# A change to a kernel

A Trainium2 kernel in raw Bass for eight cores. Each change is traced through the code before it is run; then its result is given, and at the end why.

## The inputs

From the reference program:

~~~python
kernel_name = 'mk_sandwich_d1_jaxref_1024_bdba94'
def setup_inputs(seed: int = 0):
    np.random.seed(seed)
    _w = jnp.asarray
    def _L0_attn_setup():
        import jax, jax.numpy as jnp
        import numpy as np
        B, S, H = (8, 2048, 1024)
        key = jax.random.key(seed)
        k1, k2, k3 = jax.random.split(key, 3)
        x = jax.random.normal(k1, (B, S, H), dtype=jnp.float32)
        W_qkv = jax.random.normal(k2, (3 * H, H), dtype=jnp.float32) / np.sqrt(H)
        W_out = jax.random.normal(k3, (H, H), dtype=jnp.float32) / np.sqrt(H)
        return {'x': x, 'W_qkv': W_qkv, 'W_out': W_out}
    _L0_attn_in = _L0_attn_setup()
    def _L0_ffn_setup():
        import jax, jax.numpy as jnp
        import numpy as np
        NUM_EXPERTS = 8
        TOP_K = 2
        key = jax.random.key(seed)
        ks = jax.random.split(key, 4)
        B, S, H, F = (4, 4096, 1024, 4096)
        x = jax.random.normal(ks[0], (B, S, H), dtype=jnp.float32)
        router_w = jax.random.normal(ks[1], (H, NUM_EXPERTS), dtype=jnp.float32) * 0.02
        w1 = jax.random.normal(ks[2], (H, F), dtype=jnp.float32) * 0.02
        b1 = jnp.zeros((F,), dtype=jnp.float32)
        w2 = jax.random.normal(ks[3], (F, H), dtype=jnp.float32) * 0.02
        b2 = jnp.zeros((H,), dtype=jnp.float32)
        return {'x': x, 'router_w': router_w, 'w1': w1, 'b1': b1, 'w2': w2, 'b2': b2}
    _L0_ffn_in = _L0_ffn_setup()
    _d = {
        "L0_attn_x": _L0_attn_in["x"],
        "L0_attn_W_qkv": _L0_attn_in["W_qkv"],
        "L0_attn_W_out": _L0_attn_in["W_out"],
        "L0_ffn_router_w": _L0_ffn_in["router_w"],
        "L0_ffn_w1": _L0_ffn_in["w1"],
        "L0_ffn_b1": _L0_ffn_in["b1"],
        "L0_ffn_w2": _L0_ffn_in["w2"],
        "L0_ffn_b2": _L0_ffn_in["b2"],
    }
    _x0 = _d["L0_attn_x"]
    _d["L0_attn_x"] = jax.random.normal(jax.random.fold_in(jax.random.key(seed), 1), (4, 4096, 1024), dtype=_x0.dtype)
    del _x0
    return _d
~~~

## The kernel

This version passes the check below. Parts that the changes do not touch are left out, as marked.

~~~python
import numpy as np
import ml_dtypes
import concourse.bass as bass
import concourse.mybir as mybir
from concourse.bass_utils import run_bass_kernel_spmd
F32 = mybir.dt.float32
BF16 = mybir.dt.bfloat16
AF = mybir.ActivationFunctionType
ALU = mybir.AluOpType
AX = mybir.AxisListType.X
H = 1024
HC = 8
TQ = 2048
NQT = 16
# ... lines 15 to 19 left out
KB = 1024
RT = 20
NJ = 16
NG = 8
NS = 8
# ... lines 25 to 40 left out
def js(g):
    return JO0 if g == 0 else list(range(NJ))
def fpos(g, fc):
    return g * NFC + fcs(g).index(fc)
def pair_items():
    items = [("s", 8 * g + s) for g in range(2) for s in range(NS)]
    for g in range(1, NG - 1):
# ... lines 48 to 51 left out
        items += [("s", n + s) for s in range(5, NS)]
# ... lines 53 to 56 left out
def build_program():
    nc = bass.Bass("TRN2", target_bir_lowering=False)
    def dram(name, shape, dt, kind="ExternalInput"):
        return nc.dram_tensor(name, shape, dt, kind=kind).ap()
    xo = dram("xo", [TQ, H], F32)
    xr = dram("xr", [TQ, H], F32)
    wq = dram("wq", [H, H], F32)
    wk = dram("wk", [2, 4, 128, H], F32)
    wv = dram("wv", [H, H], F32)
    wo = dram("wo", [H, H], F32)
    w1 = dram("w1", [H, FF], F32)
    w2 = dram("w2", [FF, H], F32)
    b1r = dram("b1r", [128, 32], F32)
    b2t = dram("b2t", [128, H], F32)
# ... lines 71 to 77 stand in the diff
    nc.alloc_sbuf_tensor("arena", [128, 212800], mybir.dt.uint8)
    base = nc.sbuf_base - 212800
    def at(name, cols, dt, off):
        return nc.alloc_sbuf_tensor_at(name, [128, cols], dt,
                                       offset=base + off)
    R1, R2 = 0, 64 * KB
    T1, T2, AM, BM = 128 * KB, 144 * KB, 160 * KB, 176 * KB
    ST, QT, SM = 192 * KB, 196 * KB, 204 * KB
    xnT = at("xnT", HC * TKV, BF16, R1)
    xn = at("xn", NKT * H, BF16, R2)
    wqb = at("wqb", HC * H, BF16, T1)
    wkb = at("wkb", HC * H, BF16, T2)
    wqf = at("wqf", HC * H, F32, R1)
    wkf = at("wkf", HC * H, F32, R1 + 32 * KB)
# ... lines 92 to 112 stand in the diff
    x2T = at("x2T", HC * 512, BF16, QT)
    hx = [at("hxa", 8 * 1792, BF16, R1 + 48 * KB),
          at("hxb", 8 * 1792, BF16, AM)]
    wr = [at(f"wr{n}", 8 * 512, BF16, R2 + 16 * KB + n * 8 * KB)
          for n in range(6)]
    wx = [at(f"wx{n}", 8 * 512, BF16, R1 + n * 8 * KB) for n in range(4)]
    x2r = [at("x2r0", H, F32, R1 + 76 * KB), at("x2r1", H, F32, AM + 28 * KB)]
    x2l = [at(f"x2l{p}", H, F32, R1 + 32 * KB + p * 4 * KB) for p in range(2)]
    yt = [at(f"yt{k}", H, F32, T1 + k * 4 * KB) for k in range(4)]
    b2b = at("b2b", H, F32, ST)
    small = [SM]
    def sm(name, cols, dt=F32):
        t = at(name, cols, dt, small[0])
        small[0] += (cols * (4 if dt is F32 else 2) + 31) // 32 * 32
# ... lines 127 to 131 left out
    dg = at("dg", 256, BF16, small[0])
# ... lines 133 to 167 left out
    pAll = nc.alloc_psum_tensor("pAll", [128, 4096], F32)
    bank = [pAll[:, b * 512:(b + 1) * 512] for b in range(8)]
    pair = [pAll[:, b * 1024:(b + 1) * 1024] for b in range(4)]
    tbank = [pAll[:, b * 512:(b + 1) * 512].bitcast(BF16) for b in range(8)]
    by4 = lambda a: a.rearrange("p (c q) -> p c q", c=4)
    held = []
    def sem(name):
        s = nc.alloc_semaphore(name)
        held.append(s)
        return s
    def sems(name, n):
        return [sem(f"{name}{i}") for i in range(n)]
    id_in, b_in, rw_in = (sem(n) for n in ("id_in", "b_in", "rw_in"))
    wq_in = sems("wq_in", HC)
# ... lines 182 to 188 stand in the diff
    w1_in = sems("w1_in", 8)
    w2_in = sems("w2_in", 6)
    wx_in = sems("wx_in", 2)
    x2T_in = sem("x2T_in")
    x2r_in = sems("x2r_in", 2)
    y_out = sems("y_out", 4)
    yl_out = sem("yl_out")
    am_mm, xt_mm, q_mm, b_mm = (sem(n) for n in ("am_mm", "xt_mm", "q_mm",
                                                 "b_mm"))
    s_mm, ctx_mm, o_mm = sem("s_mm"), sem("ctx_mm"), sem("o_mm")
    mt_mm, mb_mm, zz_mm, tx_mm = (sem(n) for n in ("mt_mm", "mb_mm", "zz_mm",
                                                   "tx_mm"))
    f1_mm, rt_mm, f2_mm = sem("f1_mm"), sem("rt_mm"), sem("f2_mm")
    ws_v, hs_v, ev_v, yl_v = (sem(n) for n in ("ws_v", "hs_v", "ev_v",
                                               "yl_v"))
    wq_a, wq_v, wk_v, wk1_a, wk1_v = (sem(n) for n in (
        "wq_a", "wq_v", "wk_v", "wk1_a", "wk1_v"))
    const_v = sem("const_v")
    am_a, am_v, bm_a, bm_v = (sem(n) for n in ("am_a", "am_v", "bm_a", "bm_v"))
    xst_v, xag_v, xnm_v, xln_v, xln_a = (sem(n) for n in (
        "xst_v", "xag_v", "xnm_v", "xln_v", "xln_a"))
    xrs_a, xT_a, xT_v, q_a, q_v = (sem(n) for n in (
        "xrs_a", "xT_a", "xT_v", "q_a", "q_v"))
    mx_v, sb_v, exp_a, md_v = (sem(n) for n in ("mx_v", "sb_v", "exp_a",
                                                "md_v"))
    fs_v, fe_a, pb_v, z_g, ez_a = (sem(n) for n in ("fs_v", "fe_a", "pb_v",
                                                    "z_g", "ez_a"))
    cx_a, cx_v, tc_a = sem("cx_a"), sem("cx_v"), sem("tc_a")
    l1st_v, l1ag_v, l1rs_a, l1nm_v = (sem(n) for n in (
        "l1st_v", "l1ag_v", "l1rs_a", "l1nm_v"))
    l2st_v, l2ag_v, l2rs_a, l2nm_v = (sem(n) for n in (
        "l2st_v", "l2ag_v", "l2rs_a", "l2nm_v"))
    l1ve_v, l1rs_g, l2ve_v, l2rs_g = (sem(n) for n in (
        "l1ve_v", "l1rs_g", "l2ve_v", "l2rs_g"))
    xm_a, x2_v, xnb_a = sem("xm_a"), sem("x2_v"), sem("xnb_a")
    h1_a, rl_v, re_g, rc_v, s2_v = (sem(n) for n in ("h1_a", "rl_v", "re_g",
                                                     "rc_v", "s2_v"))
    yst_v, yag_v, yve_v, yrs_g, ynm_v, ym_a, y_v = (
        sem(n) for n in ("yst_v", "yag_v", "yve_v", "yrs_g", "ynm_v", "ym_a",
# ... lines 228 to 238 left out
    def wait_w2(e, g, b, h):
        if g == 3 and b >= 5:
            e.wait_ge(wx_in[b - 5], 32)
        else:
            e.wait_ge(w2_in[(7 * g + b) % 3 * 2 + h],
# ... lines 244 to 256 stand in the diff
        if t >= 12:
            return pair[(0, 1, 3, 2)[t - 12]]
        return pair[ITEMS.index(("o", t)) % 2]
    def x2_bank(t):
        return (5, 4, 6, 7)[t - 12] if t >= 12 else 5 + t % 2
# ... lines 262 to 270 stand in the diff
        return {11: (16,), 12: (17,), 13: (18, 19), 14: (20, 21, 22),
                15: (23, 24, 25)}.get(k, (k + 5,) if 3 <= k <= 10 else ())
    def normed(e, t):
        if t % 2 == 0:
            e.wait_ge(xln_v, t // 2 + 1)
# ... lines 276 to 287 stand in the diff
        else:
            e.wait_ge(x2_out, 16 * t)
            e.wait_ge(xnb_a, t)
        e.dma_start(xf[:, :], xo[t * 128:(t + 1) * 128, :]
                    ).then_inc(xf_in, 16)
    def store_x2(e, t):
        e.wait_ge(x2_v, t + 1)
# ... lines 295 to 301 stand in the diff
        e.dma_start(x2T[:, p * 2048:(p + 1) * 2048].rearrange(
            "p (k f) -> p k f", k=2),
            xts[2 * p:2 * p + 2].rearrange("k p f -> p k f")
            ).then_inc(x2T_in, 16)
    def load_x2T(e, g):
        e.wait_ge(xt_out, 16 * (4 * g + 4))
        e.wait_ge(f1_mm, NFC * g)
        e.wait_ge(rt_mm, g)
        e.dma_start(x2T[:, :].rearrange("p (k f) -> p k f", k=4),
                    xts[4 * g:4 * g + 4].rearrange("k p f -> p k f")
                    ).then_inc(x2T_in, 16)
    def load_wq(e, c):
        e.dma_start(wqf[:, c * H:(c + 1) * H],
# ... lines 315 to 319 left out
    def prog_sync(e):
        for cp in range(4):
            load_wk(e, 0, cp)
            load_wq(e, 2 * cp)
            load_wq(e, 2 * cp + 1)
        for cp in range(4):
# ... lines 326 to 336 stand in the diff
            a = 2 * g - 2
            if g + 2 < NG:
                load_q(e, g + 2)
            if g == NG - 1:
# ... lines 341 to 354 left out
        e.wait_ge(ctx_mm, 8 * NG)
        e.wait_ge(z_g, 16 * NG)
# ... lines 357 to 359 left out
        for g in range(4):
            if g + 1 < 4:
                load_x2T(e, g + 1)
            for f in range(4 * g, 4 * g + 4):
                t = tile_of(f)
                if f == NQT - 1:
# ... lines 366 to 375 left out
    def load_w2g(e, j):
        if j == 0:
            e.wait_ge(b_mm, 16)
        else:
            e.wait_ge(ws_out, 16 * j)
        e.dma_start(ws[:, 0:2 * H].rearrange("p (r o) -> p r o", r=2),
                    w2[j * 256:(j + 1) * 256, :].rearrange(
                        "(r p) o -> p r o", p=128)).then_inc(w2g_in, 16)
    def store_ws(e, j):
        e.wait_ge(ws_v, j + 1)
        e.dma_start(w2s[:, :, j * 512:(j + 1) * 512].rearrange(
            "b p f -> p b f"),
            ws[:, :].rearrange("p (b f) -> p b f", b=7)).then_inc(ws_out, 16)
    def load_w1(e, n):
# ... lines 390 to 396 stand in the diff
            e.dma_start(w1h[n][:, :].rearrange("p (k f) -> p k f", k=8),
                        w1[:, n * 512:(n + 1) * 512].rearrange(
                            "(k p) f -> p k f", p=128)).then_inc(w1_in[n], 16)
            return
        m, k = n // 2, n % 2 * 4
        e.dma_start(w1b[m][:, k * 1024:(k + 4) * 1024].rearrange(
            "p (k f) -> p k f", k=4),
            w1[k * 128:(k + 4) * 128, m * 1024:(m + 1) * 1024].rearrange(
                "(k p) f -> p k f", p=128)).then_inc(w1_in[n], 16)
    def load_w2(e, g, b, h):
# ... lines 407 to 414 left out
        if n < 3:
            e.wait_ge(ctx_mm, 8 * NG)
# ... lines 417 to 430 left out
    def load_x2r(e, f):
# ... lines 432 to 440 left out
        if f % 4 == 0:
            e.wait_ge(x2_out, 16 * NQT)
            e.wait_ge(ctx_mm, 8 * NG)
# ... lines 444 to 449 left out
    def load_keys(e, t, src):
        row = (t % NQT) * 128
# ... lines 452 to 455 left out
    def add_z(e, g, s):
# ... lines 457 to 459 left out
        if s == 0:
            if g:
                e.wait_ge(z_g, 16 * g)
            e.tensor_tensor(zl[:, :], lo, hi, ALU.add).then_inc(z_g, 1)
            return
        e.wait_ge(z_g, n - 1)
        e.tensor_tensor(zl[:, :], zl[:, :], lo, ALU.add).then_inc(z_g, 1)
        e.wait_ge(z_g, n)
        e.tensor_tensor(zl[:, :], zl[:, :], hi, ALU.add).then_inc(z_g, 1)
    def fold_z(e, g):
        e.wait_ge(z_g, 16 * g + 15)
        if g:
# ... lines 472 to 477 stand in the diff
            load_keys(e, t, xo if t < NQT else xr)
        e.dma_start(rwb[:, :], rwr[:, :]).then_inc(rw_in, 16)
        e.wait_ge(am_mm, 16)
        for src, dst in ((wv, wvb), (wo, wob)):
            for c in range(0, HC, 2):
                e.dma_start(
                    dst[:, c * H:(c + 2) * H].rearrange("p (c o) -> p c o",
                                                        c=2),
# ... lines 486 to 504 stand in the diff
                        load_w1(e, 2)
                        load_w1(e, 3)
                    if s == 3:
                        rstd1_g(e, 12)
                        load_w1(e, 4)
                        load_w1(e, 5)
                    if s == 5:
# ... lines 512 to 524 stand in the diff
        for g in range(4):
            f = 4 * g
            e.wait_ge(rl_v, g + 1)
            e.tensor_tensor(rex[:, :], ebase[:, :], rl[:, :],
# ... lines 529 to 563 left out
    def cast_wk_a(e, cp):
        dst, src = wk_half(1, cp)
        e.wait_ge(wk_in[4 + cp], 16)
        e.copy(dst, src).then_inc(wk1_a, 1)
# ... lines 568 to 571 left out
    def cast_wq_a(e, c):
        cols = slice(c * H, c * H + 512)
        e.wait_ge(wq_in[c], 16)
        e.copy(wqb[:, cols], wqf[:, cols]).then_inc(wq_a, 1)
# ... lines 576 to 595 left out
    def copy_xT_v(e, t):
        e.wait_ge(xt_mm, t + 1)
        e.tensor_copy(xnT[:, :].rearrange("p (c t) -> p c t", t=TKV)[
            :, :, t * 128:(t + 1) * 128],
# ... lines 600 to 610 stand in the diff
        e.wait_ge(am_mm, 8 * half + i + 1)
        e.tensor_scalar(am[:, i * H + half * 512:i * H + (half + 1) * 512],
                        bank[i], 0.03125, None, ALU.mult).then_inc(am_v, 1)
    def copy_bm_v(e, n):
        hc = n // 2
        e.wait_ge(b_mm, n + 1)
        e.tensor_copy(bm[:, hc * H + 512:(hc + 1) * H],
                      bank[B_BANK[n]]).then_inc(bm_v, 1)
    def seg_max(e, g, s):
# ... lines 620 to 627 stand in the diff
        if s:
            e.wait_ge(mx_v, n)
            e.tensor_tensor(maxima(g, s), maxima(g, s), maxima(g, s - 1),
                            ALU.max).then_inc(mx_v, 1)
    def seg_sub(e, g, s):
        pr = ITEMS.index(("s", 8 * g + s)) % 2
        e.wait_ge(mx_v, 15 * g + 2 * s + 1)
        e.tensor_tensor(by4(pair[pr]), by4(pair[pr]),
                        maxima(g, s).unsqueeze(1).to_broadcast([128, 4, 256]),
                        ALU.subtract).then_inc(sb_v, 1)
    def segment(e, g, s):
        seg_max(e, g, s)
        seg_sub(e, g, s)
    def group_max(e, g):
        e.wait_ge(mt_mm, g + 1)
        e.tensor_reduce(mq[:, :], tbank[4][:, 0:256].rearrange(
            "p (t l) -> p t l", t=2), AX, ALU.max).then_inc(md_v, 1)
        e.wait_ge(md_v, 2 * g + 1)
        if g:
            e.wait_ge(mb_mm, g)
# ... lines 648 to 669 stand in the diff
        e.wait_ge(ctx_mm, 8 * g + 8)
        if g:
            e.wait_ge(o_mm, 2 * g)
        e.tensor_copy(cxT[:, 1024:2048], pair[3]).then_inc(cx_v, 1)
# ... lines 674 to 698 left out
    def norm1_add(e, i):
        p = i % 2
        e.wait_ge(xm_a, i + 1)
        e.scalar_tensor_tensor(xf[:, :], z_pair(i), rs1[:, p:p + 1], xf[:, :],
                               ALU.mult, ALU.add).then_inc(x2_v, 1)
# ... lines 704 to 725 left out
    def router_v(e, g):
# ... lines 727 to 729 left out
        wide = lambda a: a.unsqueeze(2).to_broadcast([128, 4, 8])
        lg, ex = v4(rl[:, :]), v4(rex[:, :])
        logits = v4(bank[b][:, 0:32])
# ... lines 733 to 767 left out
    def sum_w2_v(e, j):
        b = [ws[:, k * 512:(k + 1) * 512] for k in range(7)]
        e.wait_ge(w2g_in, 16 * (j + 1))
        e.tensor_tensor(b[4], b[0], b[3], ALU.add)
        e.tensor_tensor(b[5], b[2], b[3], ALU.add)
        e.tensor_tensor(b[6], b[0], b[1], ALU.add)
        e.tensor_tensor(b[1], b[1], b[3], ALU.subtract)
        e.tensor_tensor(b[2], b[2], b[0], ALU.subtract).then_inc(ws_v, 1)
    def sum_h_v(e, g, j):
        c = j % 8 * 1792
        s = lambda n, m=1: hx[j // 8][:, c + n * 256:c + (n + m) * 256]
        two = lambda a: a.rearrange("p (s t) -> p s t", s=2)
        e.wait_ge(h1_a, fpos(g, 2 * j + 1) + 1)
        e.tensor_tensor(two(s(4, 2)), two(s(0, 2)),
                        s(3).unsqueeze(1).to_broadcast([128, 2, 256]),
                        ALU.add)
        e.tensor_tensor(s(6), s(0), s(2), ALU.add).then_inc(hs_v, 1)
        e.wait_ge(hs_v, 2 * (g * NJ + js(g).index(j)) + 1)
        a11_a22 = hx[j // 8][:, c:c + 1024].rearrange(
            "p (s t) -> p s t", s=4)[:, 0:4:3]
        e.tensor_tensor(two(s(1, 2)), two(s(1, 2)), a11_a22,
                        ALU.subtract).then_inc(hs_v, 1)
    def gather_v(e, g, b, p):
        n = nth(g, b, p)
        z = bank[4 + n % 4]
        top, low = yt[p], yt[2 + p]
        lo, hi = slice(0, 512), slice(512, 1024)
        e.wait_ge(f2_mm, 2 * n + 2)
        if b == 0:
            if g == 0 and p == 0:
                e.wait_ge(b_in, 32)
                e.wait_ge(x2_out, 16 * NQT)
                e.wait_ge(xt_out, 16 * NQT)
            if g:
                e.wait_ge(y_out[2 + p], 16 * g)
            e.tensor_tensor(low[:, hi], z, b2b[:, hi],
                            ALU.add).then_inc(ev_v, 1)
        elif b == 1:
            e.tensor_tensor(low[:, lo], z, b2b[:, lo],
                            ALU.add).then_inc(ev_v, 1)
        elif b == 2:
# ... lines 809 to 814 left out
        elif b == 3:
# ... lines 816 to 819 left out
        elif b == 4:
# ... lines 821 to 824 left out
        elif b == 5:
# ... lines 826 to 832 left out
    def stats_y(e, g, b, p):
        k = (p, 2 + p)[b in (3, 6)]
        half = b in (2, 6)
        s = k * 12 + half * 6
# ... lines 837 to 843 stand in the diff
        e.wait_ge(yst_v, 8 * g + 4 + f % 4 + 1)
        e.bn_aggr(mvy[:, 2 * k:2 * k + 2],
                  sty[:, k * 12:k * 12 + 12]).then_inc(yag_v, 1)
        e.wait_ge(yag_v, f + 1)
        e.wait_ge(s2_v, g + 1)
# ... lines 849 to 854 stand in the diff
        e.wait_ge(ynm_v, 2 * f + 1)
        e.scalar_tensor_tensor(nmy[:, one], mvy[:, 2 * k:2 * k + 1], -1.0,
                               sr[:, one], ALU.mult,
                               ALU.mult).then_inc(ynm_v, 1)
    def finish_y(e, f):
        k = tile_of(f) % 4
        o = yt[k][:, :]
        e.wait_ge(ym_a, f + 1)
        e.scalar_tensor_tensor(o, o, sr[:, k:k + 1], residual(f)[:, :],
                               ALU.mult, ALU.add).then_inc(y_v, 1)
    def finish_last_v(e):
        f, k = NQT - 1, 3
# ... lines 867 to 878 left out
    def second_layer_v(e, g):
# ... lines 880 to 891 left out
        scale_y(e, f)
        gather_v(e, g, 6, 0)
        stats_y(e, g, 6, 0)
        scale_y(e, f + 1)
        finish_y(e, f)
# ... lines 897 to 900 left out
        scale_y(e, f + 2)
        finish_y(e, f + 1)
        gather_v(e, g, 6, 1)
        stats_y(e, g, 6, 1)
        if g < 3:
            scale_y(e, f + 3)
# ... lines 907 to 914 stand in the diff
        e.memset(eps[:, :], 1e-5).then_inc(const_v, 1)
        e.memset(mhalf[:, :], -0.5).then_inc(const_v, 1)
        e.memset(ebase[:, :], 2.718281828459045).then_inc(const_v, 1)
# ... lines 918 to 951 left out
        for s in range(6):
            segment(e, 0, s)
        copy_bm_v(e, 1)
        copy_bm_v(e, 3)
        segment(e, 0, 6)
        copy_bm_v(e, 5)
        segment(e, 0, 7)
        copy_bm_v(e, 7)
# ... lines 960 to 1033 stand in the diff
            norm1_shift(e, i)
            norm1_add(e, i)
            norm2_stats(e, i)
            norm2_shift(e, i)
        copy_ctx_v(e, g)
        for i in (14, 15):
            norm1_stats(e, i)
            norm1_shift(e, i)
            norm1_add(e, i)
# ... lines 1043 to 1066 left out
    def copy_xT(e, t):
        e.wait_ge(xt_mm, t + 1)
        e.copy(xnT[:, :].rearrange("p (c t) -> p c t", t=TKV)[
            :, :, t * 128:(t + 1) * 128],
            tbank[t if t < 4 else 4 + t % 4].rearrange(
# ... lines 1072 to 1081 stand in the diff
    def copy_am_a(e, half, i):
        e.wait_ge(am_mm, 8 * half + i + 1)
        e.mul(am[:, i * H + half * 512:i * H + (half + 1) * 512],
              bank[i], 0.03125).then_inc(am_a, 1)
    def copy_bm_a(e, n):
        hc = n // 2
        e.wait_ge(b_mm, n + 1)
        e.copy(bm[:, hc * H:hc * H + 512],
               bank[B_BANK[n]]).then_inc(bm_a, 1)
    def seg_exp(e, g, s):
# ... lines 1092 to 1102 stand in the diff
            m = n - 10
# ... lines 1104 to 1112 stand in the diff
        if g:
            e.wait_ge(o_mm, 2 * g)
        e.copy(cxT[:, 0:1024], pair[2]).then_inc(cx_a, 1)
    def square_z(e, g):
        q = g % 2 * 2
        e.wait_ge(zz_mm, g + 1)
        if g == NG - 1:
            e.wait_ge(l1ve_v, 2)
        e.activation(ez[:, q:q + 2], z_sums(g).rearrange(
            "p (t k) -> p t k", k=2)[:, :, 0], AF.Square,
# ... lines 1123 to 1131 stand in the diff
        r = rs1[:, p:p + 1]
        e.wait_ge(l1ag_v, i + 1)
        e.wait_ge(ez_a, i // 2 + 1)
        e.activation(r, mv1[:, 2 * p + 1:2 * p + 2], AF.Ln,
# ... lines 1136 to 1138 left out
    def norm1_a(e, i):
        p = i % 2
        e.wait_ge(l1nm_v, i + 1)
        e.wait_ge(xf_in, 16 * (i + 1))
# ... lines 1143 to 1149 left out
                     bias=eps[:, 0:1]).then_inc(l2rs_a, 1)
        e.wait_ge(l2rs_a, 2 * i + 1)
        e.activation(r, r, AF.Exp, scale=-0.5).then_inc(l2rs_a, 1)
    def norm2_a(e, i):
# ... lines 1154 to 1160 stand in the diff
    def gelu(e, g, fc):
        n = fpos(g, fc)
        b = (n + g + (n - g * NFC >= RT)) % 4
        e.wait_ge(f1_mm, n + 1)
        if n == 0:
            e.wait_ge(b_in, 16)
            e.wait_ge(s_mm, 8 * NG)
        if g == 0 and fc == 8:
            e.wait_ge(ctx_mm, 8 * NG)
        if g == 0 and fc == 16:
            e.wait_ge(o_mm, NQT)
            e.wait_ge(z_g, 16 * NG)
# ... lines 1173 to 1175 left out
        e.activation(hx[fc // 16][:, c:c + 512],
                     bank[b], AF.Gelu_apprx_tanh,
# ... lines 1178 to 1185 left out
    def finish_last_a(e):
        f, t, k = NQT - 1, NQT - 1, 3
# ... lines 1188 to 1194 left out
    def prog_scalar(e):
# ... lines 1196 to 1223 left out
        store_q(e, 3)
# ... lines 1225 to 1230 left out
        copy_bm_a(e, 2)
        seg_exp(e, 0, 6)
        copy_bm_a(e, 4)
        seg_exp(e, 0, 7)
# ... lines 1235 to 1259 stand in the diff
            seg_exp(e, g + 1, 2)
            norm2_rstd(e, a)
            norm2_a(e, a)
            seg_exp(e, g + 1, 3)
# ... lines 1264 to 1266 left out
            seg_exp(e, g + 1, 5)
            norm2_rstd(e, a + 1)
            norm2_a(e, a + 1)
            seg_exp(e, g + 1, 6)
# ... lines 1271 to 1281 stand in the diff
            norm1_a(e, i)
            norm2_a(e, i)
        copy_ctx_a(e, g)
        square_z(e, g)
# ... lines 1286 to 1295 stand in the diff
        norm1_a(e, 15)
        for n in range(13, 16):
            gelu(e, 0, FC0[n])
        norm2_a(e, 15)
        for n in range(16, 18):
            gelu(e, 0, FC0[n])
        copy_x2T(e, 14)
        for n in range(18, 20):
            gelu(e, 0, FC0[n])
        copy_x2T(e, 15)
# ... lines 1306 to 1319 left out
    def transpose_x(e, t):
# ... lines 1321 to 1324 left out
        elif t < 8:
            e.wait_ge((am_a, am_v)[t % 2], 8)
        elif t - 4 in BY_V:
# ... lines 1328 to 1330 left out
        for j in range(HC):
            ins = e.transpose(tbank[b][:, j * 128:(j + 1) * 128],
# ... lines 1333 to 1335 left out
    def project_q(e, g, j):
# ... lines 1337 to 1346 left out
        for i in range(HC):
            ins = e.matmul(
                bank[b], am[:, i * H + j * 128:i * H + (j + 1) * 128],
# ... lines 1350 to 1352 left out
    def form_b4(e):
        wait_keys(e, NKT - 1)
        for c in range(HC):
            if c % 2 == 0:
                e.wait_ge(vo_in[c // 2], 32)
            for n in range(4):
                hc, half = n // 2, n % 2
                ins = e.matmul(bank[B_BANK[n]],
# ... lines 1361 to 1366 left out
    def form_b(e, n):
# ... lines 1368 to 1370 left out
        for c in range(HC):
            ins = e.matmul(bank[B_BANK[n]],
# ... lines 1373 to 1381 left out
            e.wait_ge(q_v, 8)
            return
        was, m = ITEMS[r - 2]
        e.wait_ge(exp_a if was == "s" else x2_v, m + 1)
# ... lines 1386 to 1393 stand in the diff
        for c in range(4):
            k = (4 * s + c) * 128
            for j in range(HC):
                ins = e.matmul(z[:, c * 256:(c + 1) * 256],
                               xnT[:, j * TKV + k:j * TKV + k + 128],
                               qt[g % 2][:, j * 256:(j + 1) * 256],
                               start=j == 0, stop=j == HC - 1)
        ins.then_inc(s_mm, 1)
    def spread_max(e, g):
        e.wait_ge(mx_v, 15 * (g + 1))
        if g == 0:
            e.wait_ge(bm_v, 4)
        else:
            e.wait_ge(cx_a, g)
        for t in range(2):
            ins = e.transpose(tbank[4][:, t * 128:(t + 1) * 128],
                              maxima(g, NS - 1)[:, t * 128:(t + 1) * 128],
                              ident[:, :])
        ins.then_inc(mt_mm, 1)
    def share_max(e, g):
        e.wait_ge(md_v, 2 * g + 2)
        e.matmul(bank[4][:, 128:384], ones[:, :], dg[:, :], start=True,
                 stop=True).then_inc(mb_mm, 1)
    def sum_z(e, g):
        e.wait_ge(z_g, 16 * g + 16)
        if g == NG - 1:
            e.wait_ge(cx_a, NG)
        else:
            e.wait_ge(cx_v, g + 1)
        for t in range(2):
            ins = e.matmul(z_sums(g)[:, 2 * t:2 * t + 2],
                           zb[:, t * 128:(t + 1) * 128], ones[:, 0:2],
                           start=True, stop=True)
        ins.then_inc(zz_mm, 1)
# ... lines 1428 to 1439 stand in the diff
                e.wait_ge(tc_a, 2 * g - 2)
        for c in range(4):
            kb = 4 * s + c
            for h in range(HC):
                ins = e.matmul(
                    bank[4 + h // 2][:, h % 2 * 256:(h % 2 + 1) * 256],
# ... lines 1446 to 1450 left out
    def out_proj(e, t):
# ... lines 1452 to 1455 left out
        elif t < 14:
            e.wait_ge(h1_a, 2 * (t - 11))
        elif t == 15:
            e.wait_ge(ez_a, NG)
            e.wait_ge(tc_a, 14)
# ... lines 1461 to 1469 left out
    def transpose_x2(e, t):
# ... lines 1471 to 1473 left out
        elif t == 12:
            e.wait_ge(cx_a, NG)
        elif t == 13:
            e.wait_ge(ez_a, NG)
        else:
            e.wait_ge(x2_v, 15)
        for j in range(HC):
            ins = e.transpose(tbank[x2_bank(t)][:, j * 128:(j + 1) * 128],
                              xnb[t % 2][:, j * 128:(j + 1) * 128],
                              ident[:, :])
        ins.then_inc(tx_mm, 1)
    def ffn1(e, g, fc):
# ... lines 1486 to 1496 left out
        if n < 4:
            e.wait_ge(exp_a, 8 * NG - 1 + n // 2)
        elif n < 8:
# ... lines 1500 to 1502 left out
        for j in range(HC):
# ... lines 1504 to 1509 left out
            ins = e.matmul(bank[b].rearrange("p (k t) -> p k t", k=4), w,
# ... lines 1511 to 1520 left out
    def router(e, g):
# ... lines 1522 to 1525 left out
        for k in range(4):
            for j in range(HC):
                ins = e.matmul(
                    bank[n % 4][:, k * 8:(k + 1) * 8],
# ... lines 1530 to 1532 left out
    def ffn2(e, g, b, p):
        n = nth(g, b, p)
        if g == 0 and b == 0 and p == 0:
            e.wait_ge(tc_a, NQT)
            e.wait_ge(x2_v, NQT)
# ... lines 1538 to 1541 left out
        if b == 2 and p == 0:
            e.wait_ge(hs_v, 2 * NJ * (g + 1))
        mixed = g == 0 and b == 0 and p == 0
        for k, j in enumerate(js(0) if mixed else range(NJ)):
# ... lines 1546 to 1550 left out
            ins = e.matmul(bank[4 + n % 4], hx[j // 8][:, c:c + 128],
                           w2_half(g, b, j // 8)[:, j % 8 * 512:
                                                 (j % 8 + 1) * 512],
                           start=k == 0, stop=k == NJ - 1)
            if mixed and k == NJ - 1:
# ... lines 1556 to 1558 left out
    def prog_tensor(e):
        for c in range(HC):
            e.wait_ge(wk_v, c // 2 + 1)
            for i in range(HC):
# ... lines 1563 to 1566 left out
                ins = e.matmul(bank[i],
# ... lines 1568 to 1572 left out
        for c in range(4):
            e.wait_ge((wk1_v, wk1_a)[c // 2], 1)
            for i in range(HC):
                if c == 0:
                    e.wait_ge((am_a, am_v)[i % 2], i // 2 + 1)
                e.matmul(bank[i],
# ... lines 1579 to 1581 left out
        for i in range(HC):
            for c in range(4, HC):
                if i == 0 and c % 2 == 0:
                    e.wait_ge((wk1_v, wk1_a)[c // 2 - 2], 2)
                ins = e.matmul(bank[i],
# ... lines 1587 to 1604 left out
        for s in range(4):
            scores(e, 0, s)
# ... lines 1607 to 1609 left out
        scores(e, 0, 4)
        scores(e, 0, 5)
        form_b4(e)
        scores(e, 0, 6)
        form_b(e, 4)
        form_b(e, 5)
        scores(e, 0, 7)
        for n in range(6, 10):
            form_b(e, n)
        spread_max(e, 0)
        form_b(e, 10)
        form_b(e, 11)
# ... lines 1622 to 1639 stand in the diff
                context(e, g, s)
                if s == 3:
                    out_proj(e, a + 1)
                elif s < 3:
                    scores(e, g + 1, s + 2)
                elif s < 7:
                    scores(e, g + 1, s + 1)
        g = NG - 1
# ... lines 1648 to 1664 stand in the diff
        sum_z(e, g)
        out_proj(e, 14)
        ffn1(e, 0, FC0[6])
        ffn1(e, 0, FC0[7])
# ... lines 1669 to 1740 left out
~~~

## The check

Each version is built for the chip and then run in the instruction-level simulator with its race detector on. The run must end, and the outputs must be finite and agree with the reference within bounds. A version can fail by a data race, a semaphore race, a deadlock, NaN or inf, wrong values, a read of memory that it has not written, or a refusal by the build. The simulator fills memory that was never written with NaN and refuses most reads of bytes that still belong to an earlier tile.

## Change 1, to the kernel above

~~~diff
--- before.py
+++ after.py
@@ -71,7 +71,7 @@
     rwr = dram("rwr", [128, 64], F32)
     idb = dram("idb", [128, 128], BF16)
     y = dram("y", [TQ, H], F32, "ExternalOutput")
-    qs = dram("qs", [NG, 128, 2 * H], BF16, "Internal")
+    qs = dram("qs", [NG - 2, 128, 2 * H], BF16, "Internal")
     w2s = dram("w2s", [7, 128, NJ * 512], BF16, "Internal")
     x2s = dram("x2s", [NQT, 128, H], F32, "Internal")
     xts = dram("xts", [NQT, 128, H], BF16, "Internal")
@@ -92,21 +92,21 @@
     wvb = at("wvb", HC * H, BF16, T1)
     wob = at("wob", HC * H, BF16, T2)
     am = at("am", HC * H, BF16, AM)
-    qst = [at(f"qst{p}", 4 * H, BF16, BM + p * 8 * KB) for p in range(3)]
+    qst = [at(f"qst{g}", 4 * H, BF16, off) for g, off in enumerate(
+        (QT, BM + 8 * KB, BM, BM + 8 * KB))]
     bm = at("bm", HC * H, BF16, AM)
-    pT = [at(f"pT{n}", 1024, BF16, BM + (n + 6) % 10 * 2 * KB)
+    pT = [at(f"pT{n}", 1024, BF16, BM + n * 2 * KB)
           for n in range(10)]
-    pd = [at(f"pd{n}", 512, F32, BM + (n + 6) % 10 * 2 * KB)
-          for n in range(10)]
+    ps = [at(f"ps{n}", 512, F32, BM + n * 2 * KB) for n in range(10)]
     qt = [at(f"qt{p}", 2 * H, BF16, QT + p * 4 * KB) for p in range(2)]
     mxs = [at(f"mxs{p}", NS * 256, BF16, off)
-           for p, off in enumerate((T2 + 8 * KB, T1, BM + 8 * KB))]
+           for p, off in enumerate((T2 + 8 * KB, T1, ST))]
     cxT = at("cxT", 2 * H, BF16, T1 + 4 * KB)
     xf = at("xf", H, F32, T1 + 8 * KB)
     xnb = [at(f"xnb{p}", H, BF16, T1 + 12 * KB + p * 2 * KB) for p in range(2)]
     ws = at("ws", 7 * 512, BF16, T2)
     zl = at("zl", 512, F32, T2 + 12 * KB)
-    x2t = at("x2t", H, BF16, T2 + 14 * KB)
+    pd = at("pd", 512, F32, T2 + 14 * KB)
     w1h = [at(f"w1h{n}", HC * 512, BF16, T2 + n * 8 * KB) for n in range(2)]
     w1b = [None] + [at(f"w1b{n}", HC * 1024, BF16, R1 + (n - 1) * 16 * KB)
                     for n in range(1, 4)]
@@ -182,7 +182,7 @@
     wk_in = sems("wk_in", 8)
     x_in = sems("x_in", 16)
     vo_in = sems("vo_in", 4)
-    q_out = sems("q_out", 4)
+    q_out = sems("q_out", 3)
     q_in = sems("q_in", 2)
     xf_in, x2_out, xt_out = sem("xf_in"), sem("x2_out"), sem("xt_out")
     w2g_in, ws_out = sem("w2g_in"), sem("ws_out")
@@ -244,13 +244,13 @@
                       16 * ((7 * g + b) // 3 + 1))
     def slot(g, s):
         return pT[(8 * g + s) % 10]
-    def maxima(g, s):
+    def maxima(g, s, k=1):
         m = mxs[2 if g == 0 else g % 2]
-        return m[:, s * 256:(s + 1) * 256]
-    def differences(g, s):
+        return m[:, s * 256:(s + k) * 256]
+    def differences(g, f):
         if g == 0:
-            return bank[7][:, 0:256]
-        return pd[(8 * (g + 1) + 1) % 10][:, s % 2 * 256:(s % 2 + 1) * 256]
+            return bank[7]
+        return (pd, ps[(8 * (g + 1) + 1) % 10])[f % 2][:, :]
     def z_sums(g):
         return bank[7 if g < NG - 1 else 4][:, 384:388]
     def z_pair(t):
@@ -262,9 +262,9 @@
     def store_q(e, g):
         e.wait_ge(q_a, 6 * g + 6)
         e.wait_ge(q_v, 2 * g + 2)
-        e.dma_start(qs[2 * g:2 * g + 2].rearrange("k p f -> p k f"),
-                    qst[g % 3][:, :].rearrange("p (k f) -> p k f", k=2)
-                    ).then_inc(q_out[g], 16)
+        e.dma_start(qs[2 * g - 2:2 * g].rearrange("k p f -> p k f"),
+                    qst[g][:, :].rearrange("p (k f) -> p k f", k=2)
+                    ).then_inc(q_out[g - 1], 16)
     def x_slot(k):
         if k in (1, 2):
             return (2 * k + 2, 2 * k + 3)
@@ -276,12 +276,9 @@
         else:
             e.wait_ge(xln_a, t // 2 + 1)
     def load_q(e, g):
-        e.wait_ge(q_out[g // 2], 16)
-        if g == 0:
-            e.wait_ge(q_out[2], 16)
-        if g >= 2:
-            e.wait_ge(s_mm, 8 * (g - 1))
-        e.dma_start(qt[g % 2][:, :], qs[g]).then_inc(q_in[g % 2], 16)
+        e.wait_ge(q_out[g // 2 - 1], 16)
+        e.wait_ge(s_mm, 8 * (g - 1))
+        e.dma_start(qt[g % 2][:, :], qs[g - 2]).then_inc(q_in[g % 2], 16)
     def load_x(e, t):
         if t == 0:
             e.wait_ge(b_mm, 16)
@@ -295,7 +292,7 @@
         e.dma_start(x2s[t], xf[:, :]).then_inc(x2_out, 16)
     def store_xT(e, t):
         e.wait_ge(tc_a, t + 1)
-        e.dma_start(xts[t], x2t[:, :]).then_inc(xt_out, 16)
+        e.dma_start(xts[t], xnb[t % 2][:, :]).then_inc(xt_out, 16)
     def load_x2T0(e, p):
         e.wait_ge(xt_out, 16 * (2 * p + 2))
         e.wait_ge(s_mm, 8 * (NG - 1) + 8 * p)
@@ -326,11 +323,8 @@
             load_wk(e, 1, cp)
         e.dma_start(ident[:, :], idb[:, :]).then_inc(id_in, 16)
         e.dma_start(b1f[:, :], b1r[:, :]).then_inc(b_in, 16)
-        store_q(e, 0)
         store_q(e, 1)
-        load_q(e, 1)
         store_q(e, 2)
-        load_q(e, 0)
         load_x(e, 0)
         load_q(e, 2)
         for g in range(1, NG):
@@ -390,7 +384,7 @@
         if n == 0:
             e.wait_ge(ws_out, 16 * NJ)
         elif n == 1:
-            e.wait_ge(xt_out, 16 * NQT)
+            e.wait_ge(z_g, 16 * NG)
         else:
             e.wait_ge(s_mm, 8 * NG)
         if n < 2:
@@ -472,6 +466,14 @@
             e.wait_ge(zz_mm, g)
         e.tensor_tensor(zb[:, :], zl[:, 0:256], zl[:, 256:512],
                         ALU.add).then_inc(z_g, 1)
+    def stores_after(g, s):
+        if g == 0 and s == NS - 1:
+            return range(4)
+        if 1 <= g <= 6:
+            n = 4 + 2 * (g - 1) + (g > 1)
+            return {3: (n,), 5: (n + 1,) if g < 6 else (),
+                    7: (n + 2,) if g == 1 else ()}.get(s, ())
+        return ()
     def prog_gpsimd(e):
         e.wait_ge(wq_in[HC - 1], 16)
         for t in range(NKT):
@@ -486,19 +488,16 @@
                     src[c * 128:(c + 2) * 128, :].rearrange(
                         "(c p) o -> p c o", p=128)).then_inc(vo_in[c // 2], 16)
         load_w2g(e, 0)
-        j = 0
         for g in range(NG):
             for s in range(NS):
                 add_z(e, g, s)
                 if s == NS - 1:
                     fold_z(e, g)
-                if 1 <= g <= 5 and s in (1, 4, 7) or g == 6 and s == 1:
-                    store_ws(e, j)
-                    j += 1
-                if 1 <= j < NJ and s in (0, 2, 5) and g <= 6:
-                    if 3 * (g - 1) + (s + 2) // 3 == j:
-                        load_w2g(e, j)
-                if g == NG - 2 and s == 3:
+                for k in stores_after(g, s):
+                    store_ws(e, k)
+                    if k + 1 < NJ:
+                        load_w2g(e, k + 1)
+                if g == NG - 2 and s == 4:
                     load_w1(e, 0)
                 if g == NG - 1:
                     if s == 0:
@@ -512,13 +511,13 @@
                         rstd2_g(e, 12)
                         load_w1(e, 6)
                         load_w1(e, 7)
+        load_w1(e, 1)
         rstd1_g(e, 13)
         rstd2_g(e, 13)
         for n in range(4):
             e.wait_ge(f1_mm, 7 + 2 * n)
             load_w2(e, 0, n // 2, n % 2)
             (rstd1_g, rstd2_g)[n % 2](e, 14 + n // 2)
-        load_w1(e, 1)
         for n in range(4, 6):
             e.wait_ge(f1_mm, 14 + 2 * n)
             load_w2(e, 0, n // 2, n % 2)
@@ -600,11 +599,11 @@
             tbank[t if t < 4 else 4 + t % 4].rearrange("p (c t) -> p c t", c=HC)).then_inc(xT_v, 1)
     def copy_q_v(e, g, j):
         if g >= 3 and j == 1:
-            e.wait_ge(q_out[g - 3], 16)
+            e.wait_ge(q_out[0], 16)
         b = j % 4
         e.wait_ge(q_mm, g * HC + j + 1)
         e.tensor_copy(
-            qst[g % 3][:, :].rearrange("p (k j t) -> p k j t", k=2,
+            qst[g][:, :].rearrange("p (k j t) -> p k j t", k=2,
                                        j=HC)[:, :, j],
             bank[b].rearrange("p (k t) -> p k t", k=2)).then_inc(q_v, 1)
     def copy_am_v(e, half, i):
@@ -620,8 +619,6 @@
         n = 15 * g + 2 * s
         pr = ITEMS.index(("s", 8 * g + s)) % 2
         e.wait_ge(s_mm, 8 * g + s + 1)
-        if g == 0 and s == 0:
-            e.wait_ge(q_out[1], 16)
         e.tensor_reduce(maxima(g, s),
                         pair[pr].rearrange("p (c q) -> p q c", c=4), AX,
                         ALU.max).then_inc(mx_v, 1)
@@ -648,22 +645,24 @@
         e.tensor_scalar(dg[:, 0:128], ident[:, :], mq[:, 0:1], None, ALU.mult)
         e.tensor_scalar(dg[:, 128:256], ident[:, :], mq[:, 1:2], None,
                         ALU.mult).then_inc(md_v, 1)
-    def factor_sub(e, g, s):
-        n = 8 * g + s
+    def factor_sub(e, g, f):
+        two = lambda a: a.rearrange("p (s q) -> p s q", s=2)
         e.wait_ge(mb_mm, g + 1)
-        if g and s == 0:
+        if g and f == 1:
             e.wait_ge(z_g, 16 * g - 1)
-        if g == 0 and s:
-            e.wait_ge(fe_a, s)
-        elif s >= 2:
-            e.wait_ge(fe_a, n - 1)
-        e.tensor_tensor(differences(g, s), maxima(g, s), bank[4][:, 128:384],
+        if g == 0 and f:
+            e.wait_ge(fe_a, f)
+        elif f >= 2:
+            e.wait_ge(fe_a, 4 * g + f - 1)
+        e.tensor_tensor(two(differences(g, f)), two(maxima(g, 2 * f, 2)),
+                        bank[4][:, 128:384].unsqueeze(1).to_broadcast(
+                            [128, 2, 256]),
                         ALU.subtract).then_inc(fs_v, 1)
     def scale_p(e, g, s):
         n = 8 * g + s
         o = by4(slot(g, s))
         e.wait_ge(exp_a, n + 1)
-        e.wait_ge(fe_a, n + 1)
+        e.wait_ge(fe_a, n // 2 + 1)
         e.tensor_tensor(o, o, maxima(g, s).unsqueeze(1).to_broadcast(
             [128, 4, 256]), ALU.mult).then_inc(pb_v, 1)
     def copy_ctx_v(e, g):
@@ -837,7 +836,7 @@
         e.wait_ge(ev_v, nth(g, b, p) + 1)
         e.bn_stats(sty[:, s:s + 6], yt[k][:, half * 512:(half + 1) * 512]
                    ).then_inc(yst_v, 1)
-    def scale_y(e, f):
+    def scale_y(e, f, between=None):
         g, k = f // 4, tile_of(f) % 4
         q = g % 2 * 4 + k
         one = slice(k, k + 1)
@@ -849,6 +848,8 @@
         e.tensor_scalar(vey[:, one], mvy[:, 2 * k + 1:2 * k + 2],
                         s2[:, q:q + 1], 1e-5, ALU.mult,
                         ALU.add).then_inc(yve_v, 1)
+        if between is not None:
+            finish_y(e, between)
         e.wait_ge(yrs_g, f + 1)
         e.tensor_scalar(sr[:, one], rsy[:, one], sc[:, q:q + 1], None,
                         ALU.mult).then_inc(ynm_v, 1)
@@ -907,8 +908,7 @@
             finish_y(e, f + 2)
             finish_y(e, f + 3)
         else:
-            finish_y(e, f + 2)
-            scale_y(e, f + 3)
+            scale_y(e, f + 3, f + 2)
             finish_last_v(e)
     def prog_vector(e):
         e.memset(ones[:, :], 1.0).then_inc(const_v, 1)
@@ -960,74 +960,73 @@
         copy_bm_v(e, 9)
         group_max(e, 0)
         copy_bm_v(e, 11)
-        for s in range(4):
-            factor_sub(e, 0, s)
-        scale_p(e, 0, 0)
+        for f in range(3):
+            factor_sub(e, 0, f)
         copy_bm_v(e, 13)
-        for s in range(4, NS):
-            factor_sub(e, 0, s)
-        scale_p(e, 0, 1)
+        factor_sub(e, 0, 3)
+        for s in range(3):
+            scale_p(e, 0, s)
         copy_bm_v(e, 15)
-        for s in range(2, NS):
+        for s in range(3, NS):
             scale_p(e, 0, s)
+        j = 0
         for s in range(NS):
             segment(e, 1, s)
-        j = 0
+            if s % 2:
+                sum_w2_v(e, j)
+                j += 1
         for g in range(1, NG - 1):
             a = 2 * g - 2
             copy_ctx_v(e, g - 1)
             group_max(e, g)
             segment(e, g + 1, 0)
-            for s in range(4):
-                factor_sub(e, g, s)
+            factor_sub(e, g, 0)
+            factor_sub(e, g, 1)
             scale_p(e, g, 0)
-            for s in range(4, NS):
-                factor_sub(e, g, s)
+            factor_sub(e, g, 2)
+            factor_sub(e, g, 3)
             norm1_stats(e, a)
             seg_max(e, g + 1, 1)
             norm1_shift(e, a)
             seg_sub(e, g + 1, 1)
             norm1_add(e, a)
             scale_p(e, g, 1)
-            if j < NJ:
-                sum_w2_v(e, j)
-                j += 1
             segment(e, g + 1, 2)
             norm2_stats(e, a)
             scale_p(e, g, 2)
             norm2_shift(e, a)
             segment(e, g + 1, 3)
             scale_p(e, g, 3)
+            sum_w2_v(e, j)
+            j += 1
             segment(e, g + 1, 4)
             scale_p(e, g, 4)
             norm1_stats(e, a + 1)
             scale_p(e, g, 5)
             norm1_shift(e, a + 1)
-            if j < NJ:
+            segment(e, g + 1, 5)
+            norm1_add(e, a + 1)
+            if g < 6:
                 sum_w2_v(e, j)
                 j += 1
-            norm1_add(e, a + 1)
-            segment(e, g + 1, 5)
             norm2_stats(e, a + 1)
             scale_p(e, g, 6)
             norm2_shift(e, a + 1)
             segment(e, g + 1, 6)
             scale_p(e, g, 7)
-            if j < NJ:
+            if g == 1:
                 sum_w2_v(e, j)
                 j += 1
             segment(e, g + 1, 7)
         g = NG - 1
         copy_ctx_v(e, g - 1)
         group_max(e, g)
-        for s in range(4):
-            factor_sub(e, g, s)
+        factor_sub(e, g, 0)
+        factor_sub(e, g, 1)
         scale_p(e, g, 0)
-        for s in range(4, NS):
-            factor_sub(e, g, s)
-        for s in range(1, 5):
-            scale_p(e, g, s)
-        for s in range(5, NS):
+        factor_sub(e, g, 2)
+        factor_sub(e, g, 3)
+        for s in range(1, NS):
             scale_p(e, g, s)
         for i in (12, 13):
             norm1_stats(e, i)
@@ -1072,10 +1071,10 @@
                 "p (c t) -> p c t", c=HC)).then_inc(xT_a, 1)
     def copy_q_a(e, g, j):
         if g >= 3 and j == 0:
-            e.wait_ge(q_out[g - 3], 16)
+            e.wait_ge(q_out[0], 16)
         b = j % 4
         e.wait_ge(q_mm, g * HC + j + 1)
-        e.copy(qst[g % 3][:, :].rearrange("p (k j t) -> p k j t", k=2,
+        e.copy(qst[g][:, :].rearrange("p (k j t) -> p k j t", k=2,
                                           j=HC)[:, :, j],
                bank[b].rearrange("p (k t) -> p k t",
                                  k=2)).then_inc(q_a, 1)
@@ -1092,11 +1091,11 @@
         n = 8 * g + s
         pr = ITEMS.index(("s", n)) % 2
         e.wait_ge(sb_v, n + 1)
-        if n == 2:
-            e.wait_ge(q_out[2], 16)
+        if n == 0:
+            e.wait_ge(q_out[1], 16)
         if n == 4:
             e.wait_ge(q_out[0], 16)
-            e.wait_ge(q_out[3], 16)
+            e.wait_ge(q_out[2], 16)
         if n in (8, 9):
             e.wait_ge(pb_v, 8)
         if n >= 10:
@@ -1104,9 +1103,9 @@
             e.wait_ge(ctx_mm, m + 1)
             e.wait_ge(z_g, 16 * (m // 8) + 2 * (m % 8) + 1)
         e.activation(slot(g, s)[:, :], pair[pr], AF.Exp).then_inc(exp_a, 1)
-    def factor_exp(e, g, s):
-        e.wait_ge(fs_v, 8 * g + s + 1)
-        e.activation(maxima(g, s), differences(g, s),
+    def factor_exp(e, g, f):
+        e.wait_ge(fs_v, 4 * g + f + 1)
+        e.activation(maxima(g, 2 * f, 2), differences(g, f),
                      AF.Exp).then_inc(fe_a, 1)
     def copy_ctx_a(e, g):
         e.wait_ge(ctx_mm, 8 * g + 8)
@@ -1123,9 +1122,7 @@
             scale=1e-5 ** 0.5).then_inc(ez_a, 1)
     def copy_x2T(e, t):
         e.wait_ge(tx_mm, t + 1)
-        if t:
-            e.wait_ge(xt_out, 16 * t)
-        e.copy(x2t[:, :], tbank[x2_bank(t)]).then_inc(tc_a, 1)
+        e.copy(xnb[t % 2][:, :], tbank[x2_bank(t)]).then_inc(tc_a, 1)
     def norm1_rstd(e, i):
         p = i % 2
         q = i // 2 % 2 * 2 + p
@@ -1154,7 +1151,7 @@
         p = i % 2
         e.wait_ge(l2nm_v, i + 1)
         if i >= 2:
-            e.wait_ge(tx_mm, i - 1)
+            e.wait_ge(xt_out, 16 * (i - 1))
         e.activation(xnb[p][:, :], xf[:, :], AF.Identity,
                      bias=nm2[:, p:p + 1],
                      scale=rs2[:, p:p + 1]).then_inc(xnb_a, 1)
@@ -1235,25 +1232,24 @@
         copy_bm_a(e, 6)
         copy_bm_a(e, 8)
         copy_bm_a(e, 10)
-        for s in range(4):
-            factor_exp(e, 0, s)
+        factor_exp(e, 0, 0)
+        factor_exp(e, 0, 1)
         copy_bm_a(e, 12)
-        for s in range(4, NS):
-            factor_exp(e, 0, s)
+        factor_exp(e, 0, 2)
+        factor_exp(e, 0, 3)
         copy_bm_a(e, 14)
         for s in range(NS):
             seg_exp(e, 1, s)
         for g in range(1, NG - 1):
             a = 2 * g - 2
             copy_ctx_a(e, g - 1)
+            square_z(e, g - 1)
             if g >= 2:
                 copy_x2T(e, a - 2)
+                copy_x2T(e, a - 1)
             seg_exp(e, g + 1, 0)
-            square_z(e, g - 1)
-            for s in range(NS):
-                factor_exp(e, g, s)
-            if g >= 2:
-                copy_x2T(e, a - 1)
+            for f in range(4):
+                factor_exp(e, g, f)
             norm1_rstd(e, a)
             norm1_a(e, a)
             seg_exp(e, g + 1, 1)
@@ -1271,11 +1267,11 @@
             seg_exp(e, g + 1, 7)
         g = NG - 1
         copy_ctx_a(e, g - 1)
+        square_z(e, g - 1)
         copy_x2T(e, 10)
-        square_z(e, g - 1)
-        for s in range(NS):
-            factor_exp(e, g, s)
         copy_x2T(e, 11)
+        for f in range(4):
+            factor_exp(e, g, f)
         for n in range(4):
             gelu(e, 0, FC0[n])
         for i in (12, 13):
@@ -1286,10 +1282,10 @@
         for n in range(4, 8):
             gelu(e, 0, FC0[n])
         copy_x2T(e, 12)
+        copy_x2T(e, 13)
         norm1_a(e, 14)
         gelu(e, 0, FC0[8])
         gelu(e, 0, FC0[9])
-        copy_x2T(e, 13)
         norm2_a(e, 14)
         for n in range(10, 13):
             gelu(e, 0, FC0[n])
@@ -1386,8 +1382,8 @@
     def scores(e, g, s):
         n = 8 * g + s
         z = pair[ITEMS.index(("s", n)) % 2]
-        if s == 0:
-            e.wait_ge(q_in[g % 2], 16 * (g // 2 + 1))
+        if s == 0 and g >= 2:
+            e.wait_ge(q_in[g % 2], 16 * (g // 2))
         if g == 0:
             wait_keys(e, 4 * s + 3)
         wait_pair(e, "s", n)
@@ -1428,12 +1424,13 @@
     def context(e, g, s):
         e.wait_ge(pb_v, 8 * g + s + 1)
         if s == 0:
-            e.wait_ge(fe_a, 8 * g + 8)
+            e.wait_ge(fs_v, 4 * g + 4)
             if g:
                 e.wait_ge(cx_a, g)
                 e.wait_ge(cx_v, g)
                 e.wait_ge(ez_a, g)
             else:
+                e.wait_ge(fe_a, 4)
                 e.wait_ge(bm_a, 8)
                 e.wait_ge(bm_v, 8)
             if g >= 2:
@@ -1622,18 +1619,20 @@
         share_max(e, 0)
         for n in range(12, 16):
             form_b(e, n)
+        scores(e, 1, 0)
         for s in range(NS):
             context(e, 0, s)
-            scores(e, 1, s)
+            if s < NS - 1:
+                scores(e, 1, s + 1)
         for g in range(1, NG - 1):
             a = 2 * g - 2
             scores(e, g + 1, 0)
             spread_max(e, g)
+            sum_z(e, g - 1)
             if g >= 2:
                 transpose_x2(e, a - 2)
                 transpose_x2(e, a - 1)
             share_max(e, g)
-            sum_z(e, g - 1)
             out_proj(e, a)
             scores(e, g + 1, 1)
             for s in range(NS):
@@ -1648,17 +1647,17 @@
         ffn1(e, 0, FC0[0])
         ffn1(e, 0, FC0[1])
         spread_max(e, g)
+        sum_z(e, g - 1)
         transpose_x2(e, 10)
         transpose_x2(e, 11)
         share_max(e, g)
-        sum_z(e, g - 1)
         ffn1(e, 0, FC0[2])
         ffn1(e, 0, FC0[3])
         for s in range(NS):
             context(e, g, s)
             if s == 1:
                 out_proj(e, 12)
-            if s == 4:
+            if s == 3:
                 out_proj(e, 13)
         ffn1(e, 0, FC0[4])
         ffn1(e, 0, FC0[5])
~~~

### Trace

1. The hunks in order.
- `qs` has 6 rows. `qst` has four entries at QT, BM+8K, BM, BM+8K. `pT` loses its rotation, `ps` aliases its slots, and `mxs[2]` moves to ST. `x2t` goes, and `pd` takes T2+14K.
- `q_out` has 3 semaphores. `differences` becomes two segments wide, and `maxima` can be, by `k`. `store_q` and `load_q` are re-indexed.
- `store_xT` reads `xnb[t % 2]`. SP loses two query loads and one store.
- `load_w1(1)` waits on `z_g`. `stores_after` reschedules w2 pairs on GpSimd.
- `copy_q_*` waits change. `seg_max` loses a wait. `factor_sub` and `scale_p` count in fours.
- `scale_y` takes `between`. The Vector order changes in `segment`, `sum_w2_v` and the factors.
- `seg_exp`, `factor_exp`, `copy_x2T` and `norm2_a` waits change. The Scalar order of `square_z` and `copy_x2T` changes.
- PE: the `scores` and `context` waits change, `scores(1,0)` and `sum_z` come earlier, `out_proj(13)` moves to s=3.

2. Query staging. QT spans 196K to 204K. `qst[0]` is 8 KiB there, so k=0 falls on `qt[0]` and k=1 on `qt[1]`, with the same `j*256+t` layout. Groups 0 and 1 need no load. Does `scores(0,0)` wait for the copies? `e.wait_ge(q_v, 8)` is printed for the first two items; the ACT half is left out. `store_q(1..3)` fills rows 0:2, 2:4, 4:6. `load_q(2)` waits `q_out[0]` and reads row 0; `load_q(7)` waits `q_out[2]` and reads row 5. `scores(2,0)` waits `q_in[0]` at 16, the first load there. `load_q(4)` waits `s_mm` 24, after group 2 read `qt[0]`. `qst[3]` reuses BM+8K after `q_out[0]`, which belongs to `store_q(1)`. These close. Whether x staging uses QT when `qst[0]` is written lies in left-out lines.

3. P slots. `pT0..9` cover 176K to 196K. `seg_exp` n=0 waits `q_out[1]` (group 2, BM); n=4 waits `q_out[0]` and `q_out[2]` (BM+8K). `mxs[2]` covers slots 8 and 9, and n=8, 9 wait `pb_v` 8, after every `scale_p(0,*)`. Closed.

4. Factors. For g=1, odd f uses `ps[17%10]`, slot 7, last held by item 7 of group 0. `copy_ctx_v(0)` waited `ctx_mm` 8, and f=1 waits `z_g` 15; `add_z(0,7)` makes counts 14 and 15. f=2 waits `fe_a` 5 and f=3 waits 6, so each buffer has been read. `seg_exp(2,1)` overwrites the slot after `factor_exp`, with `norm1_rstd` and its wait on `l1rs_a` between them on ACT. For g=0, f waits `fe_a` f over bank 7: 512 fp32, one bank. The operation has one PSUM input, bank 4. `context` waits `fs_v` 4g+4, after the last read of bank 4, and for g=0 also `fe_a` 4 for bank 7. Closed.

5. w2 pairs. Vector makes j=0..3 in group 1's segment loop, three in g=1, two each in g=2..5, one in g=6: 4+3+8+1=16. GpSimd stores 0..3 at (0,7), 4, 5, 6 at g=1, 7, 8 at g=2, up to 13, 14 at g=5 and 15 at (6,3). Could `store_ws(5)` after `add_z(1,5)` block Vector? `segment(2,5)` needs `scores(2,5)`, which waits for the exp of item 20 into the slot of item 10, already summed; no cycle. `load_w1(0)` at (6,4) follows the last store. `load_w1(1)` over `zl` and `pd` waits `z_g` 128, after the final fold.

6. PE order. `scores(1,0)` now precedes `context(0,0)`, which held the waits `bm_a` 8 and `bm_v` 8. It writes pair 0. Whether `B_BANK[12..15]` touches banks 0 or 1 is left out. `sum_z(g-1)` waits `cx_v` g, made before `group_max(g)`, and `z_g` 16g, made by a fold that precedes the stores at s=7. No cycle. `out_proj(13)` waits `h1_a` 4, from the first four gelus. Closed.

7. The transposed x2 tile. `copy_x2T` now writes `xnb[t % 2]` after `tx_mm` t+1, so the transpose has read it. The removed lines were `if t: e.wait_ge(xt_out, 16 * t)`. That wait stood before `tc_a` t+1, and `store_xT(t)` waits `tc_a` t+1, so one store at a time incremented `xt_out`. Now `store_xT` is only `e.wait_ge(tc_a, t + 1)` and then the DMA. Can two stores be in flight together?

8. Middle trip g=3, a=4. ACT runs `copy_x2T(2)` and `copy_x2T(3)` back to back, before the factors. `tc_a` reaches 3, then 4, with no `xt_out` wait between. SP may issue `store_xT(2)` from `xnb[0]`, then `store_xT(3)` from `xnb[1]`, both adding 16 to `xt_out`. Then `norm2_a(4)` does `e.wait_ge(xt_out, 16 * (i - 1))`, i.e. 48, and overwrites `xnb[0]`. Stores 0 and 1 give 32. The missing 16 can be, say, 8 from store 2 and 8 from store 3. The Trainium skill's page on DMA bandwidth and descriptors says that a transfer runs on up to 16 engines finishing independently, and that two DMAs in flight sharing one semaphore let the later one's increments fill the earlier one's count. The same queue does not cure this: completion is not FIFO per issuing engine.

9. Does another wait separate them? `norm2_a(5)` waits 64, all that is issued by then, so odd tiles are exact. Even tiles are not: first trip g=2, `norm2_a(2)` waits 16 with stores 0 and 1 possibly pending; last, `norm2_a(14)` waits 208 after `copy_x2T(12)` and the moved `copy_x2T(13)`. SP's order of the two stores is left out. If `load_x(a + 1)`, which waits `xnb_a` a+1, stood between them, the second store would follow `norm2_a(a)` and the count would be exact. The printed code shows no such separation, and the old ACT order, with both copies before `norm1_a(a)`, suggests adjacent stores.

10. Remaining places. `scale_y(..., between)` puts `finish_y(f+2)` between `yve_v` and the `yrs_g` wait; its operands belong to another tile, so nothing waits on itself. `load_x2T0(0)` waits 32, and `norm2_a(3)` waits 32 while only stores 0 and 1 can exist, so it is met properly.

11. Weighing. Queries, slots, factors and w2 pairs close on waits. The open fault is `xt_out`: the wait that kept its stores one at a time is gone, while `norm2_a` for even tiles waits for an intermediate count. The same ambiguity permits overwriting `xnb` during the store, but the wait that mixed increments can meet comes first. The forecast is a semaphore race on `xt_out`, first at `norm2_a(2)`, with the reservation that SP's store order and `B_BANK` are unseen.

Verdict before the run: it fails with a semaphore race (chance of passing: 30 in 100).

### Result

The version read memory that it had not written, or went out of bounds.

~~~text
RuntimeError: Attempt to read data for sbuf tensor qt0_77 (id: 41) accessed memory that's potentially conflicting with
  - qst0_52 (line 81, 
~~~

## Trying a fix

The message, cut after `line 81,`, refuses a read through `qt0_77` of bytes held by `qst0_52`. `qst[0]` starts at QT and covers 8 KiB; `qt[0]` and `qt[1]` are its two 4 KiB halves. The changed copies write group 0 and 1 queries as `qst[g]` with g=0, but `scores` reads `qt[g % 2]`. Dropping the two query loads removed the only writes through those names, so `scores(0, 0)` meets the refusal; equal layout and `q_v` waits do not transfer ownership. The queries must be written under the names read. Reading `qst[0]` instead for groups 0 and 1 would be another way, with its second half in use after `load_q(2)` rewrites the first as `qt[0]`. Steps 7 to 9's separate `xt_out` fault is mended by ordering each odd store behind its predecessor.

~~~diff
--- before.py
+++ after.py
@@ -603,4 +603,10 @@
         b = j % 4
         e.wait_ge(q_mm, g * HC + j + 1)
+        if g == 0:
+            e.tensor_copy(qt[0][:, j * 256:(j + 1) * 256],
+                          bank[b][:, 0:256])
+            e.tensor_copy(qt[1][:, j * 256:(j + 1) * 256],
+                          bank[b][:, 256:512]).then_inc(q_v, 1)
+            return
         e.tensor_copy(
             qst[g][:, :].rearrange("p (k j t) -> p k j t", k=2,
@@ -1075,4 +1081,9 @@
         b = j % 4
         e.wait_ge(q_mm, g * HC + j + 1)
+        if g == 0:
+            e.copy(qt[0][:, j * 256:(j + 1) * 256], bank[b][:, 0:256])
+            e.copy(qt[1][:, j * 256:(j + 1) * 256],
+                   bank[b][:, 256:512]).then_inc(q_a, 1)
+            return
         e.copy(qst[g][:, :].rearrange("p (k j t) -> p k j t", k=2,
                                           j=HC)[:, :, j],
@@ -1123,4 +1134,6 @@
     def copy_x2T(e, t):
         e.wait_ge(tx_mm, t + 1)
+        if t % 2:
+            e.wait_ge(xt_out, 16 * t)
         e.copy(xnb[t % 2][:, :], tbank[x2_bank(t)]).then_inc(tc_a, 1)
     def norm1_rstd(e, i):
~~~

Both halves are now written and read through `qt`, and only the second copy increments, so `q_a` and `q_v` keep their totals. The first copy relies on its engine's order, as the `dg` pair does. The odd wait places store t behind the full count of store t-1, making the even `norm2_a` counts exact. A stall remains possible if an unseen SP line delays `store_xT(12)`; another alias or a bank order in left-out lines could also appear. Passing is moderately likely. Chance of passing: 66 in 100.

The patched version passed the check.

The run confirms the tile-name cause; the patched version was not run on a chip. For the queries the patch only quiets the check: the same bytes are written, with two copies per step. The cause's "the only writes through those names" is false, since `load_q(e, 2)` and later loads write `qt`. Its `xt_out` fault guesses at SP's left-out order; no run tested that wait alone, and it gives up copying odd tiles during the preceding store.

## Why change 1 failed

The deciding rule is the check's: most reads of bytes that still belong to an earlier tile are refused, those of `qt` in `scores` among them, however the data got there. In the version before the change, `load_q` wrote `qt` by DMA and `scores` awaited `q_in` for groups 0 and 1 too. By the code's addresses a chip would fetch the right values here, so in the query reads only the checker objects.

The trace in hindsight. Step 2 went wrong. It proved the bytes and the layout equal and took that as enough, without asking which tile name wrote them. The check's printed sentence on bytes that still belong to an earlier tile, set beside `qt[g % 2]` in `scores` and `qst[g]` in `copy_q_v`, showed the failure before the run.

Steps 7 to 9 raised a second suspicion, `xt_out`. The first run stopped without settling it, and the patched version passed with a wait added there, so whether it was needed stays open. Step 9's arithmetic (16, 64, 208) recounts correctly. Step 11 ranked that possible fault first, although the tile read is refused whatever the order in which the engines run.

To carry over. When a change drops a load because another tile at the same address already holds the data, check that the reader uses the name under which the bytes were written; equal addresses and layout do not satisfy this check.
